# A change to a kernel

A Trainium2 kernel in raw Bass. Each change is traced through the code before it is run; then its result is given, and at the end why.

## The inputs

From the reference program:

~~~python
kernel_name = 'mk_decoder_preln_d1_seqx_r4_24f6f0'
~~~

The reference program's inputs, by name, type and shape:

~~~text
x: float32 [2, 1024, 256]
ctx_1024: float32 [2, 77, 256]
L0_attn_qkv_w: float32 [256, 768]
L0_attn_qkv_b: float32 [768]
L0_attn_out_w: float32 [256, 256]
L0_attn_out_b: float32 [256]
L0_attn_g_attn: float32 [256]
L0_attn_b_attn: float32 [256]
L0_attn_g1: float32 [256]
L0_attn_b1: float32 [256]
L0_attn_g2: float32 [256]
L0_attn_b2: float32 [256]
L0_attn_w_ctx: float32 [256, 256]
L0_attn_w_x: float32 [256, 256]
L0_attn_b_inl: float32 [256]
L0_attn_ff_w1: float32 [256, 1024]
L0_attn_ff_b1: float32 [1024]
L0_attn_ff_w2: float32 [1024, 256]
L0_attn_ff_b2: float32 [256]
L0_xattn_Wq: float32 [256, 256]
L0_xattn_bq: float32 [256]
L0_xattn_Wk: float32 [256, 256]
L0_xattn_bk: float32 [256]
L0_xattn_Wv: float32 [256, 256]
L0_xattn_bv: float32 [256]
L0_xattn_Wo: float32 [256, 256]
L0_xattn_bo: float32 [256]
L0_ffn_W_in: float32 [2040, 256]
L0_ffn_b_in: float32 [2040]
L0_ffn_W_out: float32 [256, 2040]
~~~

## The kernel

This version passes the check below. Parts that the changes do not touch are left out, as marked.

~~~python
from contextlib import ExitStack
import concourse.bass as bass
from concourse import mybir
F32 = mybir.dt.float32
F32R = mybir.dt.float32r
BF16 = mybir.dt.bfloat16
ALU = mybir.AluOpType
ACT = mybir.ActivationFunctionType
AX_X = mybir.AxisListType.X
P = 128
BATCH, SEQ, D = 2, 1024, 256
TOK = BATCH * SEQ
KT = D // P
CH = 512
NCH = TOK // CH
TPC = CH // P
HEADS, HD = 16, 16
# ... lines 18 to 21 left out
NITER, DT = 8, 0.1
# ... lines 23 to 29 left out
XROWS = 3 * 2 * HD
CK = BATCH * CTXP
EPS = 1e-5
SCALE = HD ** -0.5
LEAD = 8
LOW = -1e30
# ... lines 36 to 42 stand in the diff
QUADS = HT // 4
ITS = KT * BATCH
def layer(nc, a, out_t):
    r3 = nc.dram_tensor("r3", (ITS, HT, SEQ), F32).ap()
    xr3 = nc.dram_tensor("xr3", (BATCH * KT, HT, SEQ), F32).ap()
    ctx = ExitStack()
    with ctx:
# ... lines 50 to 55 left out
        def sem(name):
            return ctx.enter_context(nc.semaphore(name))
        psum = ctx.enter_context(nc.psum_tensor("psum", [P, 8, CH], F32))
        pflat = psum[:].rearrange("p b n -> p (b n)")
        def bank(i, n=CH):
            return psum[:, i, 0:n]
        def tok(t, k, c):
            return t[:, k, bass.ds(c * CH, CH)]
        vec = sb("vec", [P, NVEC])
        mean_w = sb("mean_w", [P, P])
        ident = sb("ident", [P, P])
        ident_b = sb("ident_b", [P, P], BF16)
        caus_f = sb("caus_f", [P, P])
        causal_b = sb("causal_b", [P, P], BF16)
        vbias = sb("vbias", [P, D])
        b1_scaled = sb("b1_scaled", [P, KT])
        res = sb("res", [P, KT, TOK])
        nrm, nrm_lo = with_low("nrm", [P, KT, TOK])
        stage = sb("stage", [P, QUADS, SEQ])
        sd = sb("sd", [P, 2, 2, TPC])
        rs = sb("rs", [P, 2, 2, TPC])
# ... lines 77 to 82 left out
        w3 = sb("w3", [P, KT, 3 * D], F32, s_w3)
        def v_(name, i=0, rows=P):
            at = VEC[name][0] + i
            return vec[0:rows, at:at + 1]
        values = wide[:].rearrange("p k t -> p (k t)").rearrange("p (i t f) -> p i t f", i=ITS, f=P)
        den = wide[:].rearrange("p k t -> p (k t)").rearrange("p (i n) -> p i n", i=ITS)
        scratch = wide
# ... lines 90 to 92 left out
        prob = sb("prob", [P, 2, 2, 2, CH], F32, s_self)
# ... lines 94 to 96 left out
        k1 = sb("k1", [P, 2, 4, SEQ], F32R, s_self)
        k2 = sb("k2", [P, 2, 2, 2, SEQ], F32R, s_self)
# ... lines 99 to 165 left out
        x_in = [sem(f"x_in{c}") for c in range(NCH)]
        c_in, w_in3, w_out3, w_late, x0_in, out_st = [
            sem(n) for n in ("c_in", "w_in3", "w_out3", "w_late", "x0_in", "out_st")]
        zeros_set, ones_set = sem("zeros_set"), sem("ones_set")
        wt_bias_in = sem("wt_bias_in")
        consts, wx01_ready = sem("consts"), sem("wx01_ready")
        class Norm:
            total, mean, d_ready, sq, sqs, var, sd, rs, bc = [
                sem(f"ln_{s}") for s in ("total", "mean", "d_ready", "sq", "sqs", "var", "sd", "rs", "bc")]
            def __init__(self, at, src, ready, per, d, bank, signals, gain=None, plus=0,
                         scratch=scratch):
                self.src, self.ready, self.per, self.plus, self.d = src, ready, per, plus, d
                self.bank, self.gain, self.scratch = bank, gain, scratch
                self.at = at * NCH
                self.out, self.scaled, self.hi = [sem(f"ln{at + 1}_{n}") if n in signals else None
                                                  for n in ("out", "scaled", "hi")]
            def square(self, c):
                return self.scratch[:, :, c % 2 * CH:(c % 2 + 1) * CH]
# ... lines 184 to 197 stand in the diff
            sem(n) for n in ("mx_ps", "mx_free", "mx_row", "mx_turned", "mx_neg")]
        st_ps, prob_ready, prob_masked, vq_ready, pv_ps, o_done = [
            sem(n) for n in ("st_ps", "prob_ready", "prob_masked", "vq_ready", "pv_ps", "o_done")]
        k1_first = sem("k1_first")
        k1_in, q2k2_in, neg_in, sum_in = [[sem(f"{n}{i}") for i in range(2)] for n in ("k1_in", "q2k2_in", "neg_in", "sum_in")]
        num_in = [[sem(f"num_in{b}{i}") for i in range(2)] for b in range(BATCH)]
        rec, rec_st = sem("rec"), sem("rec_st")
        den_in = [sem(f"den_in{b}") for b in range(BATCH)]
        xq_ps, xq_hi_s, xq_free, xk_ps, xk_hi_s, xk_free, xv_ps, xv_done = [
            sem(n) for n in ("xq_ps", "xq_hi_s", "xq_free", "xk_ps", "xk_hi_s", "xk_free", "xv_ps", "xv_done")]
        xk_in, xkeys = sem("xk_in"), sem("xkeys")
        xmx_ps, xmx_free, xst_ps, xprob_ready, xpv_ps, xo_done = [
            sem(n) for n in ("xmx_ps", "xmx_free", "xst_ps", "xprob_ready", "xpv_ps", "xo_done")]
        xq2_in = [sem(f"xq2_in{i}") for i in range(3)]
        xnum_in, xsum_in = [[sem(f"{n}{i}") for i in range(2)] for n in ("xnum_in", "xsum_in")]
        xrec, xrec_st, xden_in = sem("xrec"), sem("xrec_st"), sem("xden_in")
        attn_ready, op_ps, ctx_ready = sem("attn_ready"), sem("op_ps"), sem("ctx_ready")
        y_ready, z_ps, u_ready, lag_ready, c_ps, c_ready, z_set = [
            sem(n) for n in ("y_ready", "z_ps", "u_ready", "lag_ready", "c_ps", "c_ready", "z_set")]
        wff_in, wff_h, wff_l, ff1_ps, gelu, hid_h, hid_l, ff2_ps, x0_added = [sem(n) for n in (
            "wff_in", "wff_h", "wff_l", "ff1_ps", "gelu", "hid_h", "hid_l", "ff2_ps", "x0_added")]
        xattn_ready, xo_ps = sem("xattn_ready"), sem("xo_ps")
        lg_ps, silu_ready, dec_ready, cnt_ps, msk_ready, msk_h, msk_l, out_ps, tree_out, wt_h, wt_l = [
            sem(n) for n in ("lg_ps", "silu_ready", "dec_ready", "cnt_ps", "msk_ready", "msk_h", "msk_l", "out_ps",
                             "tree_out", "wt_h", "wt_l")]
        wt_in = [sem(f"wt_in{i}") for i in range(2)]
        def place(n):
            return n // 4, n // 2 % 2, n % 2
# ... lines 226 to 229 left out
        SUNITS = len(self_units)
        self_todo = [(1, u) for u in range(LEAD, SUNITS)] + [(2, u) for u in range(LEAD)]
        self_plan = [[] for _ in self_steps]
        for _at, _unit in enumerate(self_todo):
            done = [CH - st[2] + 64 for st in self_steps]
            step = next(i for i in range(SSTEPS) if (_at + 0.5) * sum(done) <= SUNITS * sum(done[:i + 1]))
            self_plan[step].append(_unit)
        def share(n, step, quarter):
            todo = self_plan[step]
            return [(n + d, u) for d, u in todo[len(todo) * quarter // 4:len(todo) * (quarter + 1) // 4]
                    if n + d < XQUADS]
# ... lines 241 to 247 stand in the diff
        def qk_tile_of(n, step):
            return QK_TILES[8 + 2 * (n - 1) + step - 4] if n in (1, 3) and 4 <= step < 8 else None
        bank_users = [(mx_free, u + 1) for u in range(SUNITS + 1)] + [(mx_neg, 1)] \
            + [(mx_free, SUNITS + u + 1) for u in range(1, LEAD)]
        unit_slot = {(0, u): u for u in range(SUNITS)}
        unit_slot.update({(1, u): SUNITS + u + (u > 0) for u in range(LEAD)})
        turn_slot, qk_slot = {0: SUNITS + 1}, {}
# ... lines 255 to 274 left out
        def cols_of(c):
            return slice(c * CH, (c + 1) * CH)
# ... lines 277 to 290 left out
        def hi_of(tree):
            return tree_w[tree][2]
        STEPS = TREES * NCH
# ... lines 294 to 300 stand in the diff
            return slice((u // 2) * CH, (u // 2 + 1) * CH)
        def state(n):
            return (nrm, act_u)[n % 2]
# ... lines 304 to 344 left out
        def flat(t):
            return t[:].rearrange("p k t -> p (k t)")
        block = ctx.enter_context(nc.Block())
# ... lines 348 to 357 stand in the diff
                    sp.wait_ge(mx_turned, n - 1)
                for h in range(4):
                    rows = slice(64 * qd + HD * h, 64 * qd + HD * h + HD)
                    sp.dma_start(k1[rows, qd, h, at].bitcast(F32), nat_hi[rows, 2 + m, at]).then_inc(done, 16)
            def load_q2k2(n):
                b, m, qd = place(n)
# ... lines 364 to 379 left out
            def pack_self(n):
                b, m, qd = place(n)
                sp.wait_ge(o_done, 2 * n + 2)
                sp.dma_start(sums[64 * qd:64 * qd + 64, 2 * b + m, :], stage[HD:P:32, qd, :]).then_inc(sum_in[qd], 16)
                for h in range(4):
                    sp.dma_start(nrm[64 * qd + HD * h:64 * qd + HD * h + HD, m, b * SEQ:(b + 1) * SEQ],
                                 stage[32 * h:32 * h + HD, qd, :]).then_inc(num_in[b][qd], 16)
            def spread_self(i):
                sp.wait_ge(rec, i + 1)
                sp.dma_start(r3[i].rearrange("h (s n) -> (h s) n", s=HD), recip[:, i, :]).then_inc(rec_st, 16)
                sp.wait_ge(vq_ready, 2 * i + 2)
                sp.wait_ge(rec_st, 16 * i + 16)
# ... lines 392 to 407 stand in the diff
            load_q2k2(1)
            for n in range(XQUADS):
                if n + 2 < XQUADS:
                    b, m, qd = place(n + 2)
                    sp.wait_ge(qk_hi, qk_at(2 * b + 1, 2 + m) + 1)
                    load_k1(n + 2, k1_in[qd], whole)
                if 2 <= n + 1 < XQUADS:
                    b, m, qd = place(n + 1)
                    sp.wait_ge(qk_lo, qk_at(2 * b + 1, m) + 1)
# ... lines 417 to 425 left out
            sp.wait_ge(attn_ready, NCH)
# ... lines 427 to 429 left out
            sp.dma_start(x0[:], a["xT"]).then_inc(x0_in, 16)
# ... lines 431 to 458 left out
            def pack_values(n):
                b, m, qd = cross(n)
                sp.wait_ge(xo_done, 2 * n + 2)
                for h in range(4):
                    sp.dma_start(quot_b[b][64 * qd + HD * h:64 * qd + HD * h + HD, 0, m, :],
                                 stage[32 * h:32 * h + HD, qd, :]).then_inc(xnum_in[qd], 16)
            load_neg(0)
            for n in range(XQUADS):
                if n + 1 < XQUADS:
                    load_neg(n + 1)
                if n + 2 < XQUADS:
                    b, m, qd = cross(n + 2)
                    sp.wait_ge(xq_free, 2 * (2 * b + 1) + m + 1)
                    if n == 0:
                        sp.wait_ge(ff1_ps, FT * NCH)
# ... lines 474 to 494 left out
            for c in range(NCH):
                sp.wait_ge(tree_out, c + 2)
                sp.dma_start(out_t[:, :, c * CH:(c + 1) * CH], res[:, :, c * CH:(c + 1) * CH]).then_inc(out_st, 16)
            sp.wait_ge(out_st, 16 * NCH)
        @block.gpsimd
# ... lines 500 to 517 stand in the diff
                pool.tensor_tensor(nat_lo[:, t, at].bitcast(F32R), nat_lo[:, t, at], nat_hi[:, t, at], ALU.subtract)\
                    .then_inc(qk_lo, 1)
            def copy_values(n):
                b, m, qd = place(n)
# ... lines 522 to 524 left out
                pool.tensor_tensor(vq[:, qd, :, :, 0:HD],
                                   values[:, 2 * b + m, :, 64 * qd:64 * qd + 64].rearrange("p t (h d) -> p t h d", h=4),
                                   vbias[:, at].rearrange("p (o h d) -> p o h d", o=1, h=4)
                                   .to_broadcast([P, SEQ // P, 4, HD]), ALU.add).then_inc(vq_ready, 1)
# ... lines 529 to 535 stand in the diff
                    if diag:
                        for p in range(2):
                            pool.wait_ge(prob_ready, 2 * (n * SSTEPS + s) + p + 1)
                            blk = prob[:, s % 2, p, :, q0:q0 + P]
                            pool.affine_select(out=blk, in_=blk, compare_op=ALU.is_ge, fill=0.0, base=0,
# ... lines 541 to 546 stand in the diff
            pool.wait_ge(w_out3, 48)
            pool.wait_ge(attn_ready, NCH)
            pool.tensor_scalar(wx01[:], w3[:, :, 2 * D:3 * D], DT * DT, None, ALU.mult).then_inc(wx01_ready, 1)
            pool.memset(xvq[:], 1.0).then_inc(zeros_set, 1)
            pool.wait_ge(zeros_set, 5)
            pool.memset(xk_raw[XROWS:XROWS + 2], 1.0).then_inc(zeros_set, 1)
            pool.wait_ge(zeros_set, 6)
# ... lines 554 to 569 left out
                ins = pool.tensor_scalar(kbd[:, h, :].rearrange("p (k n) -> p k n", k=KT), xk_hi, v_("hmask", h),
                                         None, ALU.mult)
            ins.then_inc(zeros_set, 1)
            pool.wait_ge(xk_in, 16 * 12)
            pool.wait_ge(zeros_set, 7)
# ... lines 575 to 580 left out
            def pack_sums(n):
                b, m, qd = cross(n)
                pool.wait_ge(xo_done, 2 * n + 2)
                pool.dma_start(xsums[64 * qd:64 * qd + 64, 2 * b + m, :], stage[HD:P:32, qd, :]).then_inc(xsum_in[qd], 16)
            def spread_cross(i):
                b, m = i // KT, i % KT
                pool.wait_ge(xrec, i + 1)
                pool.dma_start(xr3[i].rearrange("h (s n) -> (h s) n", s=HD), xrecip[:, i, :]).then_inc(xrec_st, 16)
# ... lines 589 to 604 left out
                split_weights(t)
            spread_cross(3)
            for t in range(4, TREES):
# ... lines 608 to 617 stand in the diff
                    if L.at + c >= 2:
                        act.wait_ge(L.sqs, L.at + c - 1)
                    act.activation(L.square(c), L.d[:, :, cols_of(c)], ACT.Square).then_inc(L.sq, 1)
                return chunk
            def deviation(L):
                def chunk(c):
                    act.wait_ge(L.var, L.at + c + 1)
                    if L.at + c >= 2:
                        act.wait_ge(L.rs, L.at + c - 1)
# ... lines 627 to 635 stand in the diff
                    act.activation(nrm[:, k, cols_of(c)], nrm[:, k, cols_of(c)], ACT.Identity, bias=v_("b_attn", k))\
                        .then_inc(ln1.out, 1)
            def qk_high(c, t):
                at = slice(c % 2 * CH, (c % 2 + 1) * CH)
                if c >= 2:
                    for qd in range(2):
                        act.wait_ge(q2k2_in[qd], 16 * 18 * (t % 2 + 1))
                act.wait_ge(qk_ps, qk_at(c, t) + 1)
                act.activation(nat_hi[:, t, at].bitcast(F32R), qk_bank(c, t), ACT.Identity, bias=v_("bqk", t))\
                    .then_inc(qk_hi, 1)
                act.activation(nat_lo[:, t, at].bitcast(F32), qk_bank(c, t), ACT.Identity, bias=v_("bqk", t))\
                    .then_inc(qk_raw, 1)
# ... lines 648 to 681 stand in the diff
                act.wait_ge(pv_ps, 2 * n + c + 1)
                if n >= 2 and c == 0:
                    last = n - 2
# ... lines 685 to 687 left out
            for n in range(XQUADS):
# ... lines 689 to 700 left out
                if n == 4:
                    act.wait_ge(qk_ps, len(QK_TILES))
                    for i, w in enumerate(("wo", "wctx", "wx")):
                        act.dma_start(w3[:, :, i * D:(i + 1) * D], a[w]).then_inc(w_out3, 16)
# ... lines 705 to 710 left out
            def first_state(c):
                for k in range(KT):
                    act.wait_ge(b1_set, 1)
                    act.wait_ge(ln2.scaled, 2 * c + k + 1)
                    act.activation(nrm[:, k, cols_of(c)], nrm[:, k, cols_of(c)], ACT.Identity,
                                   bias=b1_scaled[:, k:k + 1], scale=1 / (DT * DT)).then_inc(y_ready, 1)
# ... lines 717 to 748 left out
            def third_high(c):
                for k in range(KT):
                    act.wait_ge(ln3.scaled, 2 * c + k + 1)
                    act.activation(rounded(nrm_hi[:, c, k, :]), nrm[:, k, cols_of(c)], ACT.Identity,
                                   bias=v_("b2", k)).then_inc(ln3.hi, 1)
            def context_keys():
                act.wait_ge(xk_ps, KT)
                for m in range(KT):
                    act.activation(xk_hi[:, m, :].bitcast(F32R), context_bank(m), ACT.Identity,
                                   bias=v_("xbk", m)).then_inc(xk_hi_s, 1)
# ... lines 759 to 762 left out
            act.sem_inc(gelu, 4)
            act.sem_inc(ff2_ps, 1)
            deviation(ln3)(1)
            def xq_high(c, m):
                act.wait_ge(xq_ps, 2 * c + m + 1)
                act.wait_ge(x0_added, 2 * NCH)
                act.activation(rounded(xq_part(c, m, 0)), bank(xq_bank(c)), ACT.Identity, bias=v_("xbq", m))\
                    .then_inc(xq_hi_s, 1)
            for c in range(NCH):
                norm, nc = norm_beside(c)
                for m in range(FT + 1):
                    if m < FT:
# ... lines 775 to 777 left out
                        act.activation(hid[:, m, :], bank(ff1_bank(m)), ACT.Gelu, bias=v_("ffb1", m)).then_inc(gelu, 1)
# ... lines 779 to 831 left out
            def tree_high(c):
# ... lines 833 to 835 left out
                act.activation(rounded(tree_hi[:, c % 2]), nrm[:, :, cols_of(c)], ACT.Copy).then_inc(ln5.hi, 1)
# ... lines 837 to 839 left out
            def activate(st):
# ... lines 841 to 844 left out
                for half in range(2):
                    act.activation(silu[:, st.buf, half, :], bank(logit_bank(st.g, half)), ACT.Silu,
                                   bias=wt_bias[:, st.tree, half:half + 1]).then_inc(silu_ready, 1)
# ... lines 848 to 867 left out
        def _(dve):
            def total(L):
                def chunk(c):
                    dve.wait_ge(*((x_in[c], 16) if L.ready is None else (L.ready, L.per * (c + 1) + L.plus)))
                    if L.at + c >= 2:
                        dve.wait_ge(L.mean, L.at + c - 1)
# ... lines 874 to 876 left out
            def center(L):
                def chunk(c):
                    dve.wait_ge(L.mean, L.at + c + 1)
                    for k in range(KT):
                        dve.tensor_tensor(L.d[:, k, cols_of(c)], L.src[:, k, cols_of(c)], bank(L.bank(c)), ALU.subtract)\
                            .then_inc(L.d_ready, 1)
                return chunk
            def total_squares(L):
                def chunk(c):
                    dve.wait_ge(L.sq, L.at + c + 1)
                    if L.at + c >= 2:
                        dve.wait_ge(L.var, L.at + c - 1)
                    dve.tensor_tensor(L.sum_of(1, c), L.square(c)[:, 0], L.square(c)[:, 1], ALU.add).then_inc(L.sqs, 1)
                return chunk
            def invert(L):
                def chunk(c):
                    dve.wait_ge(L.sd, L.at + c + 1)
                    if L.at + c >= 2:
                        dve.wait_ge(L.bc, L.at + c - 1)
                    dve.reciprocal(rs[:, c % 2, 0, :], sd[:, c % 2, 0, :]).then_inc(L.rs, 1)
                return chunk
            def scale(L):
                def chunk(c):
                    dve.wait_ge(L.bc, L.at + c + 1)
                    for k in range(KT):
                        at, r = nrm[:, k, cols_of(c)], bank(L.bank(c))
                        if L.gain:
                            dve.scalar_tensor_tensor(at, at, v_(L.gain, k), r, ALU.mult, ALU.mult).then_inc(L.scaled, 1)
# ... lines 905 to 935 stand in the diff
                if u == 0 and n >= 1:
                    dve.wait_ge(mx_row, n)
                dve.tensor_reduce(part_max[:].rearrange("q (j p i) k -> q p j i k", j=2, p=2)[:, :, :, i, kt],
                                  bank(5 + unit_slot[n, u] % 3).rearrange("q (p j k) -> q p j k", p=2, j=2),
                                  AX_X, ALU.max).then_inc(mx_free, 1)
            def gather(n):
                dve.wait_ge(mx_free, (n + 1) * SUNITS)
# ... lines 943 to 951 left out
            def invert_sums(i):
                for qd in range(2):
                    dve.wait_ge(sum_in[qd], 16 * (i + 1))
                dve.reciprocal(recip[:, i, :], sums[:, i, :]).then_inc(rec, 1)
            def normalize(c):
# ... lines 957 to 959 left out
                    dve.wait_ge(num_in[b][qd], 16 * 4 * KT)
                num = nrm[:, :, cols_of(c)]
                dve.tensor_tensor(num, num, den[:, KT * b:KT * b + KT, at], ALU.mult).then_inc(attn_ready, 1)
# ... lines 963 to 997 stand in the diff
                if u == 0:
                    negate(0)
            for n in range(XQUADS):
                for k, (d, u) in enumerate(self_todo):
                    if n + d < XQUADS:
                        maximum(n + d, u)
                    if k == SUNITS // 2 and n >= 2 and n % 2 == 0:
                        invert_sums(n // 2 - 1)
                    if (d, u) == (1, SUNITS - 1) and n + 1 < XQUADS:
# ... lines 1007 to 1016 left out
            def add_attention(c):
                dve.wait_ge(ctx_ready, 2 * c + 2)
                at = cols_of(c)
                dve.tensor_tensor(res[:, :, at], attn_o[:, :, at], res[:, :, at], ALU.add).then_inc(res1, 1)
            skewed((normalize_late, 0), (scale(ln2), 5), (invert(ln2), 4), (total_squares(ln2), 3), (center(ln2), 2),
                   (add_attention, 1), (total(ln2), 1))
            def add_state(c):
                for m in range(KT):
                    dve.wait_ge(y_ready, UNITS * NITER + 2 * c + m + 1)
                    at = res[:, m, cols_of(c)]
                    dve.scalar_tensor_tensor(at, nrm[:, m, cols_of(c)], DT * DT, at, ALU.mult, ALU.add).then_inc(res2, 1)
# ... lines 1028 to 1032 left out
            def advance(n, u):
                now, nxt = state(n)[:, u % 2, unit_at(u)], state(n + 1)[:, u % 2, unit_at(u)]
                dve.wait_ge(u_ready, UNITS * n + u + 1)
                if n == 0:
                    dve.scalar_tensor_tensor(nxt, now, 1 - DT * DT, nxt, ALU.mult, ALU.add).then_inc(y_ready, 1)
# ... lines 1038 to 1041 left out
            def look_back(n, u):
                dve.wait_ge(y_ready, UNITS * (n + 1) + u + 1)
                dve.scalar_tensor_tensor(lag[:, u % 2, unit_at(u)], state(n + 1)[:, u % 2, unit_at(u)],
                                         -(2 - DT - DT * DT) / (1 - DT), state(n)[:, u % 2, unit_at(u)],
                                         ALU.mult, ALU.add).then_inc(lag_ready, 1)
# ... lines 1047 to 1050 left out
            def context_values():
# ... lines 1052 to 1055 left out
                for b in range(BATCH):
                    dve.wait_ge(xv_ps, b + 1)
                    dve.wait_ge(zeros_set, 5)
                    dve.tensor_tensor(xvq[0:CTX, b, :, 0:HD], bank(6 + b, D)[0:CTX].rearrange("p (h d) -> p h d", d=HD),
                                      xvbias[0:CTX, :].rearrange("p (h d) -> p h d", d=HD), ALU.add).then_inc(xv_done, 1)
# ... lines 1061 to 1086 left out
            dve.sem_inc(res4, 2)
# ... lines 1088 to 1152 left out
            def add_cross(c, m):
                dve.wait_ge(xo_ps, 2 * c + m + 1)
                at = res[:, m, cols_of(c)]
                dve.scalar_tensor_tensor(at, bank(xo_bank(c, m)), v_("xbo", m), at, ALU.add, ALU.add).then_inc(res5, 1)
            def invert_cross(i):
# ... lines 1158 to 1160 left out
                dve.reciprocal(xrecip[:, i, :], xsums[:, i, :]).then_inc(xrec, 1)
            def normalize_cross(c):
# ... lines 1163 to 1166 left out
                dve.tensor_tensor(num, num, den, ALU.mult).then_inc(xattn_ready, 1)
            def tree_low(c):
                dve.wait_ge(ln5.hi, c + 1)
                at = cols_of(c)
                dve.tensor_tensor(rounded(nrm_lo[:, :, at]), nrm[:, :, at], tree_hi[:, c % 2], ALU.subtract)\
                    .then_inc(ln5.scaled, 1)
# ... lines 1173 to 1222 left out
            dve.sem_inc(tree_out, 1)
# ... lines 1224 to 1230 left out
            def mask(st):
# ... lines 1232 to 1235 left out
                dve.scalar_tensor_tensor(masked[:, st.buf], psum[:, 4:6, :], 0.0, silu[:, st.buf],
                                         ALU.is_equal, ALU.mult).then_inc(msk_ready, 1)
# ... lines 1238 to 1240 left out
            def add_out(st):
# ... lines 1242 to 1244 left out
                dve.tensor_tensor(res[:, :, st.at], psum[:, 6:8, :], res[:, :, st.at], ALU.add).then_inc(tree_out, 1)
            def last_norm(g):
# ... lines 1247 to 1268 left out
                if g == 12:
                    center(ln5)(3)
# ... lines 1271 to 1274 left out
                if g == 16:
                    scale(ln5)(3)
                if g == 17:
                    tree_low(3)
# ... lines 1279 to 1285 stand in the diff
                    pe.matmul(bank(L.bank(c)), mean_w[:], L.sum_of(0, c), start=True, stop=True).then_inc(L.mean, 1)
                return chunk
            def variance(L):
                def chunk(c):
                    pe.wait_ge(L.sqs, L.at + c + 1)
                    for t in range(TPC):
                        mm = pe.matmul(bank(L.bank(c))[:, t:t + 1], L.sum_of(1, c)[:, t * P:(t + 1) * P],
                                       mean_w[:, 0:1], start=True, stop=True)
                    mm.then_inc(L.var, 1)
                return chunk
# ... lines 1296 to 1316 stand in the diff
                    mm = pe.matmul(qk_bank(c, t), w3[:, k, t * P:(t + 1) * P], nrm[:, k, cols_of(c)],
# ... lines 1318 to 1324 stand in the diff
                    for k in range(KT):
                        at = (2 * u + t) * P
                        mm = pe.matmul(bank(2 + u % 2)[:, t * D:(t + 1) * D], nrm[:, k, at:at + P],
                                       w3[:, k, 2 * D:3 * D], start=k == 0, stop=k == 1)
                mm.then_inc(v_ps, 1)
            def unit(n, u):
                b, m, qd = place(n)
                kt, i = self_units[u]
                at = unit_slot[n, u]
                pe.wait_ge(qk_hi, qk_at(2 * b + i // TPC, m) + 1)
                if n == 0 and u == 0:
                    pe.wait_ge(consts, 1)
                    pe.wait_ge(k1_first, 16 * 4)
                elif n == 0 and i == kt == TPC:
                    pe.wait_ge(k1_in[0], 16 * 4)
                elif u == 0:
                    pe.wait_ge(k1_in[qd], 16 * 4 * (n // 2 + 1))
                if at >= 3:
                    pe.wait_ge(*slot_free(at))
                else:
                    pe.wait_ge(qk_raw, at + 1)
                heads = bank(5 + at % 3).rearrange("q (h k) -> q h k", h=4)
                mm = pe.matmul(heads, rounded(nat_hi[:, m, i * P:(i + 1) * P]), k1[:, qd, :, kt * P:(kt + 1) * P],
                               start=True, stop=i != kt)
                if i == kt:
                    mm = pe.matmul(heads, ident_b[:],
                                   causal_b[:].rearrange("q (h k) -> q h k", h=1).to_broadcast([P, 4, P]),
                                   start=False, stop=True)
                mm.then_inc(mx_ps, 1)
            def turn(n):
                pe.wait_ge(mx_row, n + 1)
                pe.wait_ge(*slot_free(turn_slot[n]))
                pe.transpose(bank(5 + turn_slot[n] % 3, P)[0:32], row_max[:], ident[:]).then_inc(mx_turned, 1)
# ... lines 1358 to 1367 left out
            def weigh(n, s):
# ... lines 1369 to 1378 left out
                for h in range(4):
                    mm = pe.matmul(psum[32 * h:32 * h + 32, 4, q0:CH], vq[:, qd, kt, h, :],
                                   prob[:, s % 2, h // 2, h % 2, q0:CH], start=first, stop=last)
                if last:
                    mm.then_inc(pv_ps, 1)
            def ahead(n, s, quarter):
                for at, u in share(n, s, quarter):
                    unit(at, u)
                if turns_after(n, s, quarter):
# ... lines 1388 to 1420 stand in the diff
                unit(1, u)
            for n in range(XQUADS):
                b, m, qd = place(n)
                pe.wait_ge(q2k2_in[qd], 16 * 18 * (n // 2 + 1))
                pe.wait_ge(neg_in[qd], 16 * (n // 2 + 1))
                if n == 0:
                    pe.wait_ge(keys_one, 32)
                    pe.wait_ge(v_done, 8)
                    pe.wait_ge(qk_raw, 8)
# ... lines 1430 to 1455 left out
            def context_part(c):
                if c < 2:
                    pe.wait_ge(ctx_ready, 2 * c + 6)
                else:
                    pe.wait_ge(ln2.scaled, 2 * (c + 1))
# ... lines 1461 to 1475 left out
            def cross_unit(n, i):
# ... lines 1477 to 1482 left out
                else:
                    pe.wait_ge(gelu, FT * NCH + 4)
# ... lines 1485 to 1488 left out
            def cross_turn(n):
                at = slot_of(n, 8)
                pe.wait_ge(xmx_free, max(at - 1, slot_of(n, 7) + 1))
                pe.transpose(bank(slot_bank(at), P)[0:32], xrow_max[:, n % 2, :], ident[:]).then_inc(xmx_ps, 1)
# ... lines 1493 to 1666 left out
            def logits(st):
                if st.tree == 0:
                    pe.wait_ge(ln5.scaled, st.chunk + 1)
# ... lines 1670 to 1703 left out
            def last_norm(g):
# ... lines 1705 to 1712 left out
                if g == 6:
                    pe.wait_ge(res5, 2 * NCH)
# ... lines 1715 to 1729 left out
def kernel(**inp):
# ... lines 1731 to 1738 left out
    A, X, T = "L0_attn_", "L0_xattn_", "L0_ffn_"
# ... lines 1740 to 1747 left out
    sel = np.ones((P, 2 * P), np.float32)
    sel[:, :INNER], sel[:, P:] = turn[:, :INNER], turn[:, INNER:]
    qkv_b = f[A + "qkv_b"]
    vec = {"bqk": cols(qkv_b[:2 * D]), "bo": cols(f[A + "out_b"]), "binl": cols(f[A + "b_inl"]),
# ... lines 1752 to 1757 stand in the diff
    for n in ("g_attn", "b_attn", "g1", "b1", "g2", "b2"):
        vec[n] = cols(f[A + n])
    win = f[T + "W_in"].reshape(TREES, NODES, KT, P).transpose(0, 3, 2, 1)
    wout = f[T + "W_out"].T.reshape(TREES, NODES, D)
    wt = np.zeros((TREES, P, WT), np.float32)
    wtb = np.ones((P, TREES, 2), np.float32)
# ... lines 1764 to 1769 left out
    arrays = {
        "xT": tiles(f["x"].reshape(TOK, D).T),
# ... lines 1772 to 1775 left out
        "wqkv": tiles(f[A + "qkv_w"]),
        "vbias": np.tile(qkv_b[None, 2 * D:], (P, 1)),
# ... lines 1778 to 1793 left out
~~~

## The check

Each version is built for the chip and then run in the instruction-level simulator with its race detector on. The run must end, and the outputs must be finite and agree with the reference within bounds. A version can fail by a data race, a semaphore race, a deadlock, NaN or inf, wrong values, a read of memory that it has not written, or a refusal by the build. The simulator fills memory that was never written with NaN and refuses most reads of bytes that still belong to an earlier tile.

## Change 1, to the kernel above

~~~diff
--- before.py
+++ after.py
@@ -36,7 +36,7 @@
 VEC = {}
 for _name, _n in [("bqk", 4), ("g_attn", 2), ("b_attn", 2), ("bo", 2), ("g1", 2), ("b1", 2), ("binl", 2),
                   ("g2", 2), ("b2", 2), ("ffb1", FT), ("ffb2", 2), ("xbq", 2), ("xbk", 2), ("xbo", 2),
-                  ("eps", 1), ("hmask", P // HD), ("jmask", 2)]:
+                  ("eps", 1), ("eps_twice", 1), ("hmask", P // HD), ("jmask", 2)]:
     VEC[_name] = (sum(n for _, n in VEC.values()), _n)
 NVEC = sum(n for _, n in VEC.values())
 HT = P // HD
@@ -184,14 +184,14 @@
             def sum_of(self, what, c):
                 return self.scratch[:, what, (2 + c % 2) * CH:(3 + c % 2) * CH]
         res1, res2, res4, res5 = sem("res1"), sem("res2"), sem("res4"), sem("res5")
-        ln1 = Norm(0, nrm, None, 0, res, lambda c: c, ("out", "scaled"))
+        ln1 = Norm(0, nrm, None, 0, res, lambda c: (0, 1, 4, 1)[c], ("out", "scaled"),
+                   scratch=prob[:].rearrange("p a b c n -> p (a b c n)").rearrange("p (k t) -> p k t", k=KT))
         ln2 = Norm(1, res, res1, 1, nrm, lambda c: (5, 6, 4, 7)[c], ("scaled",), "g1",
                    scratch=scratch2)
         ln3 = Norm(2, res, res2, 2, nrm, lambda c: (0, 5, 6, 7)[c], ("out", "scaled", "hi"), "g2")
         ln4 = Norm(3, res, res4, 2, nrm, lambda c: 6 + c % 2, ("out",), plus=2)
         ln5 = Norm(4, res, res5, 2, nrm, lambda c: (7, 5, 3, 3)[c], ("out", "scaled", "hi"))
-        rs2, r1sq, v2, sd2, xl_ready, b1_set = [
-            sem(n) for n in ("rs2", "r1sq", "v2", "sd2", "xl_ready", "b1_set")]
+        xl_bc, xl_scaled, b1_set, mean_in = [sem(n) for n in ("xl_bc", "xl_scaled", "b1_set", "mean_in")]
         qk_ps, qk_hi, qk_raw, qk_lo, v_ps, v_done, keys_one = [
             sem(n) for n in ("qk_ps", "qk_hi", "qk_raw", "qk_lo", "v_ps", "v_done", "keys_one")]
         mx_ps, mx_free, mx_row, mx_turned, mx_neg = [
@@ -241,7 +241,7 @@
         def turns_after(n, step, quarter):
             todo = self_plan[step]
             return n + 1 < XQUADS and (2, 1) in todo[len(todo) * quarter // 4:len(todo) * (quarter + 1) // 4]
-        QK_TILES = [(c, t) for c in range(2) for t in (2, 0, 3, 1)] \
+        QK_TILES = [(0, 2), (0, 0), (1, 2), (1, 0), (0, 3), (0, 1), (1, 3), (1, 1)] \
             + [(c, t) for m in range(KT) for c in (2, 3) for t in (2 + m, m)]
         def qk_at(c, t):
             return QK_TILES.index((c, t))
@@ -294,7 +294,7 @@
         by_batch = [range(b * NCH // BATCH, (b + 1) * NCH // BATCH) for b in range(BATCH)]
         def qk_bank(c, t):
             if c < 2:
-                return bank((5, 6, 7, 0, 1, 0, 1, 0)[qk_at(c, t)])
+                return bank((5, 6, 7, 0, 0, 1, 0, 1)[qk_at(c, t)])
             return bank(5 + qk_slot[c, t] % 3)
         UNITS = 2 * NCH
         def unit_at(u):
@@ -348,10 +348,9 @@
         @block.sync
         def _(sp):
             for c in range(NCH):
+                sp.dma_start(nrm[:, :, c * CH:(c + 1) * CH], a["xT"][:, :, c * CH:(c + 1) * CH]).then_inc(x_in[c], 16)
                 if c == 1:
-                    sp.wait_ge(c_in, 16 * 4)
-                sp.dma_start(nrm[:, :, c * CH:(c + 1) * CH], a["xT"][:, :, c * CH:(c + 1) * CH]).then_inc(x_in[c], 16)
-            sp.dma_start(w3[:], a["wqkv"]).then_inc(w_in3, 16)
+                    sp.dma_start(w3[:], a["wqkv"]).then_inc(w_in3, 16)
             def load_k1(n, done, at):
                 b, m, qd = place(n)
                 if n >= 2:
@@ -392,16 +391,17 @@
                 sp.dma_start(den[:, i, :], r3[i].rearrange("h (u n) -> h u n", u=1).to_broadcast([HT, HD, SEQ]))\
                     .then_inc(den_in[i // KT], 16)
             whole = slice(0, SEQ)
-            sp.wait_ge(ones_set, 1)
-            for j in range(2):
-                sp.dma_start(k2[XROWS + j:XROWS + j + 1, :, :, 1 - j, :].rearrange("r a p n -> r (a p) n").bitcast(F32),
-                             k1[0:1, 1, :, :].bitcast(F32)).then_inc(keys_one, 16)
+            sp.wait_ge(zeros_set, 1)
             sp.wait_ge(qk_hi, qk_at(0, 2) + 1)
             load_k1(0, k1_first, slice(0, CH))
             sp.wait_ge(qk_hi, qk_at(1, 2) + 1)
             load_k1(0, k1_in[0], slice(CH, SEQ))
             load_k1(1, k1_in[1], whole)
-            sp.wait_ge(consts, 1)
+            sp.wait_ge(ones_set, 1)
+            for j in range(2):
+                sp.dma_start(k2[XROWS + j:XROWS + j + 1, :, :, 1 - j, :].rearrange("r a p n -> r (a p) n").bitcast(F32),
+                             k1[0:1, 1, :, :].bitcast(F32)).then_inc(keys_one, 16)
+            sp.wait_ge(zeros_set, 4)
             sp.wait_ge(qk_lo, qk_at(1, 0) + 1)
             load_q2k2(0)
             load_neg_max(0)
@@ -500,18 +500,18 @@
         def _(pool):
             pool.memset(part_max[:], -3e38)
             pool.memset(k1[:].bitcast(F32), 0.0).then_inc(zeros_set, 1)
+            pool.wait_ge(c_in, 16 * 3)
+            pool.tensor_copy(ident_b[:], ident[:])
+            pool.tensor_copy(causal_b[:], caus_f[:])
+            pool.sem_inc(consts, 1)
             pool.memset(k2[:].bitcast(F32), 0.0).then_inc(zeros_set, 1)
             pool.wait_ge(zeros_set, 2)
             pool.memset(k2[XROWS:XROWS + 2].bitcast(F32), 1.0).then_inc(ones_set, 1)
             pool.wait_ge(ones_set, 1)
-            pool.wait_ge(c_in, 16 * 4)
-            pool.tensor_copy(ident_b[:], ident[:])
-            pool.tensor_copy(causal_b[:], caus_f[:])
             pool.memset(vq[:], 1.0).then_inc(zeros_set, 1)
             pool.wait_ge(zeros_set, 3)
             pool.memset(q2[XROWS:P].bitcast(F32), 0.0).then_inc(zeros_set, 1)
             pool.wait_ge(zeros_set, 4)
-            pool.sem_inc(consts, 1)
             def qk_low(c, t):
                 pool.wait_ge(qk_raw, qk_at(c, t) + 1)
                 at = slice(c % 2 * CH, (c % 2 + 1) * CH)
@@ -529,7 +529,7 @@
             for c, t in QK_TILES[:8]:
                 qk_low(c, t)
             pool.wait_ge(w_in3, 32)
-            pool.wait_ge(v_done, 8)
+            pool.wait_ge(v_done, 4)
             copy_values(0)
             for n in range(XQUADS):
                 for s, (c, kt, q0, diag, first, last) in enumerate(self_steps):
@@ -541,6 +541,7 @@
                                                pattern=[[0, 2], [1, P]], channel_multiplier=-1)\
                                 .then_inc(prob_masked, 1)
                     if s == 4 and n + 1 < XQUADS:
+                        pool.wait_ge(v_done, 4 * place(n + 1)[0] + 4)
                         copy_values(n + 1)
                     if qk_tile_of(n, s):
                         qk_low(*qk_tile_of(n, s))
@@ -608,10 +609,11 @@
                 split_weights(t)
         @block.scalar
         def _(act):
-            for t, n in ((vec[:], "vec"), (ident[:], "ident"), (caus_f[:], "causal"), (mean_w[:], "mean_w")):
+            act.dma_start(mean_w[:], a["mean_w"]).then_inc(mean_in, 16)
+            for t, n in ((vec[:], "vec"), (ident[:], "ident"), (caus_f[:], "causal")):
                 act.dma_start(t, a[n]).then_inc(c_in, 16)
             act.dma_start(vbias[:], a["vbias"]).then_inc(w_in3, 16)
-            act.wait_ge(c_in, 64)
+            act.wait_ge(c_in, 48)
             def square(L):
                 def chunk(c):
                     act.wait_ge(L.d_ready, 2 * (L.at + c) + 2)
@@ -627,9 +629,12 @@
                     act.activation(sd[:, c % 2, 0, :], bank(L.bank(c), TPC), ACT.Sqrt, bias=v_("eps"))\
                         .then_inc(L.sd, 1)
                 return chunk
-            def second_deviation(c):
-                act.wait_ge(v2, c + 1)
-                act.activation(sd[:, c % 2, 1, :], sd[:, c % 2, 1, :], ACT.Sqrt, bias=v_("eps")).then_inc(sd2, 1)
+            def both_deviations(c):
+                act.wait_ge(ln1.var, c + 1)
+                if c >= 2:
+                    act.wait_ge(ln1.rs, c - 1)
+                act.activation(sd[:, c % 2, 1, :], bank(ln1.bank(c), TPC), ACT.Sqrt, bias=v_("eps_twice"), scale=1 + EPS)
+                act.activation(sd[:, c % 2, 0, :], bank(ln1.bank(c), TPC), ACT.Sqrt, bias=v_("eps")).then_inc(ln1.sd, 1)
             def first_bias(c):
                 for k in range(KT):
                     act.wait_ge(ln1.scaled, 2 * c + k + 1)
@@ -648,34 +653,32 @@
             def keep_values(u):
                 b, tt = u // 4, 2 * (u % 4)
                 act.wait_ge(v_ps, u + 1)
-                act.wait_ge(ln1.var, NCH)
                 act.activation(values[:, 2 * b:2 * b + 2, tt:tt + 2, :],
                                bank(2 + u % 2).rearrange("p (t k f) -> p k t f", t=2, k=KT), ACT.Copy).then_inc(v_done, 1)
+            act.activation(sd[:, 0, 0, 0:1], v_("eps"), ACT.Sqrt)
             square(ln1)(0)
-            deviation(ln1)(0)
+            both_deviations(0)
             square(ln1)(1)
-            second_deviation(0)
-            deviation(ln1)(1)
-            second_deviation(1)
+            both_deviations(1)
             first_bias(0)
             square(ln1)(2)
             qk_high(0, 2)
+            qk_high(0, 0)
             first_bias(1)
-            deviation(ln1)(2)
-            qk_high(0, 0)
+            both_deviations(2)
+            qk_high(1, 2)
+            qk_high(1, 0)
+            first_bias(2)
             square(ln1)(3)
-            second_deviation(2)
-            qk_high(0, 3)
-            qk_high(0, 1)
-            qk_high(1, 2)
-            deviation(ln1)(3)
-            qk_high(1, 0)
-            second_deviation(3)
-            first_bias(2)
-            qk_high(1, 3)
-            qk_high(1, 1)
+            keep_values(0)
+            both_deviations(3)
+            keep_values(1)
+            keep_values(2)
             first_bias(3)
-            for u in range(8):
+            keep_values(3)
+            for c, t in QK_TILES[4:8]:
+                qk_high(c, t)
+            for u in range(4, 8):
                 keep_values(u)
             def read_out(n, c):
                 b, m, qd = place(n)
@@ -905,31 +908,25 @@
                         else:
                             dve.tensor_tensor(at, at, r, ALU.mult).then_inc(L.out, 1)
                 return chunk
-            dve.wait_ge(c_in, 64)
-            dve.tensor_scalar(b1_scaled[:], vec[:, VEC["b1"][0]:VEC["b1"][0] + KT], 1 / (DT * DT), None, ALU.mult)\
-                .then_inc(b1_set, 1)
-            def invert_first(c):
-                r, r2 = rs[:, c % 2, 0, :], rs[:, c % 2, 1, :]
+            def scale_bias():
+                dve.wait_ge(c_in, 48)
+                dve.tensor_scalar(b1_scaled[:], vec[:, VEC["b1"][0]:VEC["b1"][0] + KT], 1 / (DT * DT), None, ALU.mult)\
+                    .then_inc(b1_set, 1)
+            def invert_both(c):
                 dve.wait_ge(ln1.sd, c + 1)
                 if c >= 2:
-                    dve.wait_ge(ln1.bc, c - 1)
-                dve.reciprocal(r, sd[:, c % 2, 0, :]).then_inc(xl_ready, 1)
-                dve.wait_ge(xl_ready, c + 1)
-                dve.tensor_tensor(r2, r, r, ALU.mult).then_inc(r1sq, 1)
-                dve.wait_ge(r1sq, c + 1)
-                dve.tensor_tensor(sd[:, c % 2, 1, :], r2, bank(ln1.bank(c), TPC), ALU.mult).then_inc(v2, 1)
-            def invert_second(c):
-                dve.wait_ge(sd2, c + 1)
-                dve.reciprocal(rs[:, c % 2, 1, :], sd[:, c % 2, 1, :]).then_inc(ln1.rs, 1)
+                    dve.wait_ge(xl_bc, c - 1)
+                dve.reciprocal(rs[:, c % 2], sd[:, c % 2]).then_inc(ln1.rs, 1)
             def scale_twice(c):
                 dve.wait_ge(ln1.bc, c + 1)
                 for k in range(KT):
+                    dve.scalar_tensor_tensor(nrm[:, k, cols_of(c)], res[:, k, cols_of(c)], v_("g_attn", k),
+                                             bank(ln1.bank(c)), ALU.mult, ALU.mult).then_inc(ln1.scaled, 1)
+            def scale_once(c):
+                dve.wait_ge(xl_bc, c + 1)
+                for k in range(KT):
                     at = res[:, k, cols_of(c)]
-                    dve.tensor_tensor(at, at, bank(ln1.bank(c)), ALU.mult).then_inc(rs2, 1)
-                dve.wait_ge(rs2, 2 * c + 2)
-                for k in range(KT):
-                    dve.scalar_tensor_tensor(nrm[:, k, cols_of(c)], res[:, k, cols_of(c)], v_("g_attn", k), bank(4),
-                                             ALU.mult, ALU.mult).then_inc(ln1.scaled, 1)
+                    dve.tensor_tensor(at, at, bank(ln1.bank(c)), ALU.mult).then_inc(xl_scaled, 1)
             def maximum(n, u):
                 kt, i = self_units[u]
                 dve.wait_ge(mx_ps, n * SUNITS + u + 1)
@@ -963,35 +960,37 @@
             total(ln1)(0)
             center(ln1)(0)
             total(ln1)(1)
+            scale_bias()
             total_squares(ln1)(0)
             center(ln1)(1)
-            invert_first(0)
+            invert_both(0)
             total_squares(ln1)(1)
-            invert_second(0)
-            invert_first(1)
+            scale_twice(0)
+            invert_both(1)
             total(ln1)(2)
-            scale_twice(0)
-            invert_second(1)
+            scale_once(0)
+            scale_twice(1)
             center(ln1)(2)
-            scale_twice(1)
             total_squares(ln1)(2)
+            scale_once(1)
+            invert_both(2)
             total(ln1)(3)
-            invert_first(2)
-            center(ln1)(3)
+            scale_twice(2)
             dve.wait_ge(consts, 1)
             for u in range(SUNITS):
                 maximum(0, u)
-                if u == 1:
-                    invert_second(2)
+                if u == 0:
+                    scale_once(2)
+                if u == 2:
+                    center(ln1)(3)
+                if u == 4:
                     total_squares(ln1)(3)
-                if u == 3:
-                    scale_twice(2)
-                if u == 5:
-                    invert_first(3)
+                if u == 6:
+                    invert_both(3)
                 if u == 8:
-                    invert_second(3)
+                    scale_twice(3)
                 if u == 10:
-                    scale_twice(3)
+                    scale_once(3)
             gather(0)
             for u in range(LEAD):
                 maximum(1, u)
@@ -1279,7 +1278,7 @@
             tree_steps(decisions, mask, add_out, last_norm)
         @block.tensor
         def _(pe):
-            pe.wait_ge(c_in, 64)
+            pe.wait_ge(mean_in, 16)
             def mean(L):
                 def chunk(c):
                     pe.wait_ge(L.total, L.at + c + 1)
@@ -1296,21 +1295,27 @@
             def spread_out(L):
                 def chunk(c):
                     pe.wait_ge(L.rs, L.at + c + 1)
-                    if L is ln1 and c >= 1:
-                        pe.wait_ge(L.scaled, 2 * c)
-                    for i in range(2 if L is ln1 else 1):
-                        for t in range(TPC):
-                            mm = pe.matmul(bank((L.bank(c), 4)[i])[:, t * P:(t + 1) * P],
-                                           rs[:, c % 2, i, t:t + 1].to_broadcast([P, P]), ident[:],
-                                           start=True, stop=True)
-                    mm.then_inc(L.bc, 1)
+                    spread(rs[:, c % 2, 0], L.bank(c)).then_inc(L.bc, 1)
                 return chunk
+            def spread(columns, at):
+                for t in range(TPC):
+                    mm = pe.matmul(bank(at)[:, t * P:(t + 1) * P], columns[:, t:t + 1].to_broadcast([P, P]), ident[:],
+                                   start=True, stop=True)
+                return mm
+            def spread_twice(c):
+                pe.wait_ge(ln1.rs, c + 1)
+                spread(rs[:, c % 2, 1], ln1.bank(c)).then_inc(ln1.bc, 1)
+            def spread_once(c):
+                pe.wait_ge(ln1.scaled, 2 * c + 2)
+                spread(rs[:, c % 2, 0], ln1.bank(c)).then_inc(xl_bc, 1)
             def qk_projection(c, t):
                 pe.wait_ge(w_in3, 32)
                 pe.wait_ge(ln1.out, 2 * c + 2)
                 if c < 2:
-                    if qk_at(c, t) > 4:
-                        pe.wait_ge(qk_raw, qk_at(c, t) - 1)
+                    if qk_at(c, t) >= 3:
+                        sem_of, value = [(xl_scaled, 2), (qk_raw, 4), (xl_scaled, 8), (qk_raw, 5),
+                                         (qk_raw, 6)][qk_at(c, t) - 3]
+                        pe.wait_ge(sem_of, value)
                 else:
                     pe.wait_ge(*slot_free(qk_slot[c, t]))
                 for k in range(KT):
@@ -1318,7 +1323,7 @@
                                    start=k == 0, stop=k == 1)
                 mm.then_inc(qk_ps, 1)
             def values_of(u):
-                pe.wait_ge(ln1.out, 2 * NCH)
+                pe.wait_ge(ln1.out, 2 * (u // 2) + 2)
                 if u >= 2:
                     pe.wait_ge(v_done, u - 1)
                 for t in range(2):
@@ -1388,33 +1393,45 @@
                     turn(n + 1)
             mean(ln1)(0)
             mean(ln1)(1)
+            pe.wait_ge(c_in, 48)
             variance(ln1)(0)
+            spread_twice(0)
             variance(ln1)(1)
-            spread_out(ln1)(0)
             mean(ln1)(2)
-            spread_out(ln1)(1)
+            spread_twice(1)
+            spread_once(0)
             qk_projection(0, 2)
             qk_projection(0, 0)
+            spread_once(1)
             variance(ln1)(2)
-            qk_projection(0, 3)
-            mean(ln1)(3)
-            qk_projection(0, 1)
             qk_projection(1, 2)
-            unit(0, 0)
-            unit(0, 1)
             qk_projection(1, 0)
-            spread_out(ln1)(2)
-            variance(ln1)(3)
-            for u in range(2, 6):
+            spread_twice(2)
+            for u in range(SUNITS):
                 unit(0, u)
-            qk_projection(1, 3)
-            qk_projection(1, 1)
-            for u in range(6, SUNITS):
-                unit(0, u)
+                if u == 1:
+                    spread_once(2)
+                if u == 2:
+                    pe.wait_ge(xl_scaled, 4)
+                    mean(ln1)(3)
+                if u == 4:
+                    values_of(0)
+                if u == 5:
+                    variance(ln1)(3)
+                if u == 7:
+                    values_of(1)
                 if u == 9:
-                    spread_out(ln1)(3)
-                if u % 3 == 2 and u // 3 in range(4, 12):
-                    values_of(u // 3 - 4)
+                    spread_twice(3)
+                if u == 10:
+                    values_of(2)
+                if u == 12:
+                    spread_once(3)
+                if u == 13:
+                    values_of(3)
+                if u >= 15 and u % 3 == 0 and u < 27:
+                    qk_projection(*QK_TILES[4 + (u - 15) // 3])
+                if u in (27, 29, 31, 33):
+                    values_of(4 + (u - 27) // 2)
             for u in range(LEAD):
                 if u == 1:
                     turn(0)
@@ -1752,6 +1769,7 @@
            "ffb1": cols(f[A + "ff_b1"]), "ffb2": cols(f[A + "ff_b2"]), "xbq": cols(f[X + "bq"]),
            "xbk": cols(f[X + "bk"]), "xbo": cols(f[X + "bo"]),
            "eps": np.full((P, 1), EPS, np.float32),
+           "eps_twice": np.full((P, 1), EPS * EPS, np.float32),
            "hmask": np.arange(P)[:, None] // HD == np.arange(P // HD)[None],
            "jmask": np.where(np.arange(P)[:, None] < XROWS, np.arange(P)[:, None] // HD % 2,
                              np.arange(P)[:, None] - XROWS) == np.arange(2)[None]}
~~~

### Trace

1. Hunks in order.
- `VEC`: new column `eps_twice`, filled by the host in the last hunk.
- `ln1`: banks become (0,1,4,1); scratch moves to `prob`.
- Semaphores: `rs2, r1sq, v2, sd2, xl_ready` go; `xl_bc, xl_scaled, mean_in` come.
- `QK_TILES`, `qk_bank`: new order, banks (5,6,7,0,0,1,0,1).
- Sync: `w3` load moves up; the `keys_one` copies move below the `load_k1` calls; new waits `zeros_set` 1 and 4.
- GpSimd: the `ident_b`/`causal_b` copies and `pool.sem_inc(consts, 1)` move up between the `k1` and `k2` memsets; `v_done` waits change.
- Scalar: `mean_w` on `mean_in`, `c_in` total 48, `both_deviations`, a warm-up `Sqrt` into `sd`, new order.
- Vector: `scale_bias`, `invert_both`, `scale_twice`, `scale_once`, new order.
- Tensor: `spread*`, new `qk_projection` waits, `values_of` wait, new order.

2. DMA counts. `c_in` now has three DMAs, 48, and all four waiters use 48. `mean_in` has one DMA and `pe.wait_ge(mean_in, 16)`. `w_in3` keeps `w3` and `vbias` until its waits at 32. The counts agree.

3. `consts`. The GpSimd stream before the change:
`tensor_copy(ident_b)`, `tensor_copy(causal_b)`, `memset(vq).then_inc(zeros_set, 1)`, `wait_ge(zeros_set, 3)`, `memset(q2).then_inc`, `wait_ge(zeros_set, 4)`, `sem_inc(consts, 1)`.
There the bare increment stood behind waits on engine-attached increments of later instructions. After the change:
`pool.wait_ge(c_in, 16 * 3)`, `tensor_copy(ident_b[:], ident[:])`, `tensor_copy(causal_b[:], caus_f[:])`, `pool.sem_inc(consts, 1)`.
Neither copy carries `then_inc`, and no wait stands between them and the increment. Does `consts >= 1` still mean the copies are done? The Trainium skill, "PSUM — Partial Sum Buffer", states that sequencer-only instructions such as semaphore operations wait only for earlier instructions to be dispatched, and that only an increment attached to the engine instruction fires on completion. So `consts` can reach 1 with both copies, and the earlier memsets, in flight.

4. Readers behind `consts`. TensorE `unit(0, 0)`: `pe.wait_ge(consts, 1)`, then for `i == kt` the matmul reads `ident_b[:]` and `causal_b[:]`. `self_units` is left out; the first diagonal unit comes at the latest at `i == kt == TPC`, which the printed code names. VectorE: `dve.wait_ge(consts, 1)`, then `maximum(0, u)` writes `part_max`, which `pool.memset(part_max[:], -3e38)` wrote with no increment.
Is there another path from GpSimd to these accesses? `unit(0, 0)` also waits `qk_hi`, `qk_raw >= 1` (ScalarE, no GpSimd ancestor) and `k1_first >= 64`. The `k1_first` DMAs follow `sp.wait_ge(zeros_set, 1)`, the increment on the `k1` memset. That memset is issued after the `part_max` memset, so at best it covers `part_max`. It is issued before both copies, so it says nothing about them. `k1_in[0]` follows the same wait only; `ones_set` and `zeros_set >= 4` stand later on the sync queue, after `load_k1(1, ...)`. `qk_lo` gates `load_q2k2(0)`, which TensorE meets only in the later `for n in range(XQUADS)` loop. The GpSimd writes of `ident_b` and `causal_b` and the TensorE reads in the first diagonal unit have no completion edge: a data race, independent of timing.

5. Warm-up `act.activation(sd[:, 0, 0, 0:1], v_("eps"), ACT.Sqrt)`. It follows `act.wait_ge(c_in, 48)`, so `vec` is loaded. `both_deviations(0)` overwrites the same element. Between them stands `square(ln1)(0).then_inc(L.sq, 1)`, then `sqs`, then `var`, and `act.wait_ge(ln1.var, 1)` closes the chain through a later ScalarE instruction's completion.

6. `both_deviations`/`invert_both`. Only the second activation increments `ln1.sd`; both are on ScalarE, listed as strict FIFO, and write different columns. Reuse of `sd` at c=2,3 waits `ln1.rs >= 1, 2`. Reuse of `rs` waits `xl_bc >= c - 1`, raised by `spread_once`, the later of the two TensorE readers. Value: 1/sqrt((1+eps)v + eps²) equals r1·r2 with r1² = 1/(v+eps) and r2² = 1/(v·r1² + eps), since (v+eps)(v/(v+eps)+eps) = v + eps·v + eps². The arithmetic matches.

7. `scale_twice` reads `res`, `scale_once` overwrites it on the same engine. `scale_once(c)` waits `xl_bc >= c+1`, from `spread_once(c)`, which waits `ln1.scaled >= 2c+2`. That same wait guards the bank overwrite.

8. Banks 0, 1, 4.
- Bank 0: tile 3 `(1,0)` waits `xl_scaled >= 2`, after `scale_once(0)`. Tile 4 waits `qk_raw >= 4`, tile 3's last read. Tile 6 waits `qk_raw >= 5`.
- Bank 1: `mean(3)` waits `xl_scaled >= 4`; tile 5 waits `xl_scaled >= 8`; tile 7 waits `qk_raw >= 6`.
- Bank 4: chunk 2 only; `scale_once(2)` precedes the `maximum` calls after `maximum(0, 0)`, and TensorE later waits on those through `mx_free`.
- Banks 5, 6, 7: tiles 0 to 2, then units 0 to 2 wait `qk_raw >= at + 1`.
Each overwrite has its wait.

9. Scratch. `prob` holds 2·2·2·512 = 4096 floats, viewed as [2, 2048]; `square` uses columns 0 to 1023 and `sum_of` 1024 to 2047, in bounds. `values` in `wide` no longer shares bytes with the `ln1` scratch, which accounts for the dropped `ln1.var` wait. The later writers of `prob` are left out.

10. Values. `values_of(u)` reads tokens 256u to 256u+255, chunk `u // 2`, and waits `ln1.out >= 2(u//2)+2`. `copy_values(0)` needs batch 0, u = 0 to 3, `v_done >= 4`; batch 1 waits 8. The `keys_one` copies read `k1[0:1, 1]`, while `load_k1(1)` writes rows 64 and up of that slice, and `load_k1(0)` writes `qd = 0`: disjoint.

11. Cycles in the interleave, taking the streams together.
- TensorE `qk_projection(1, 2)` needs `first_bias(1)`, which follows `qk_high(0, 0)` and needs `scale_twice(1)`, itself needing `spread_twice(1)`, issued earlier.
- `spread_twice(2)` needs `invert_both(2)`, then `both_deviations(2)`, then `variance(2)`, issued before.
- `spread_once(2)` at u=1 needs `scale_twice(2)`, before the `maximum` loop. VectorE `scale_once(2)` follows `maximum(0,0)`; units 0, 1 need no `mx_free`.
- `center(3)` after `maximum(0,2)` needs `mean(3)` at u=2. Unit 5 needs `mx_free >= 3`; `variance(3)` after it needs `total_squares(3)`, after `maximum(0,4)`, available.
- `invert_both(3)` after `maximum(0,6)` needs `both_deviations(3)`, behind `keep_values(0)`, with `values_of(0)` at u=4. Unit 9 needs `mx_free >= 7`, given.
- `scale_twice(3)` after `maximum(0,8)` needs `spread_twice(3)` after unit 9. `values_of(2)` at u=10 needs `v_done >= 1`. `scale_once(3)` after `maximum(0,10)` needs `spread_once(3)` after unit 12, which needs `mx_free >= 10`, given.
- `values_of(3)` needs `v_done >= 2`, from `keep_values(1)`.
No cycle appears. The four late projections need u up to 24 and `values_of(7)` u=33, which fits a causal 8×8 count of 36 units.

12. Weighing. Counts, banks, arithmetic and the interleave close. The open finding is steps 3 and 4: `pool.sem_inc(consts, 1)` lost the waits that made it a completion signal, so the first diagonal `unit(0, u)` reads `ident_b` and `causal_b` with no order against the GpSimd copies. The missing edge exists on every schedule. `consts` has one increment and waits at 1, so a semaphore race ranks below it. The forecast is a data race at that matmul.

Verdict before the run: it fails with a data race (chance of passing: 14 in 100).

### Result

The version failed with a data race.

~~~text
RaceCondition: Single-core race (core 0)
READ(causal_b) without proper synchronization with prior op WRITE(causal_b) which is Pool instruction #8, but this READ is only synchronized with Pool instructions through #6.
Prior Instruction I-539 :  PL TensorCopy out=[dt.bfloat16@causal_b_set:[[128, 128], [1, 128]]] in=[dt.float32@caus_f_set:[[128, 128], [1, 128]]] 
Current Instruction I-4549 :  PE Matmult out=[dt.float32@psum_set+2560:[[4096, 128], [1, 512]]] in=[dt.bfloat16@causal_b_set:[[128, 128], [0, 4], [1, 128]], dt.bfloat16@ident_b_set:[[128, 128], [1, 128]]] start_tensor_calc=False stop_tensor_calc=True tile_size=(128, 128) tile_position=(0, 0)  update:S[mx_ps]++1
~~~

## Trying a fix

Steps 3 and 4 found this fault: I-539, Pool instruction #8, is the `causal_b` copy, and I-4549 is the diagonal matmul, ordered only through #6. The repair needs a completion edge; an increment on the last copy also covers the earlier `ident_b` copy.

~~~diff
--- before.py
+++ after.py
@@ -503,6 +503,5 @@
             pool.wait_ge(c_in, 16 * 3)
             pool.tensor_copy(ident_b[:], ident[:])
-            pool.tensor_copy(causal_b[:], caus_f[:])
-            pool.sem_inc(consts, 1)
+            pool.tensor_copy(causal_b[:], caus_f[:]).then_inc(consts, 1)
             pool.memset(k2[:].bitcast(F32), 0.0).then_inc(zeros_set, 1)
             pool.wait_ge(zeros_set, 2)
~~~

The single increment of `consts` now fires when the `causal_b` copy completes, which each core reaches only after its share of the `ident_b` copy and both earlier memsets. TensorE and VectorE still wait for 1, so no count changes, and the early position stays. The copies wait only on `c_in`, so no new cycle arises. A fault hidden behind this one, for instance in the left-out later users of `prob`, remains the main risk. Chance of passing: 86 in 100.

The patched version passed the check.

The pass confirms in the simulator, not on a chip, that the completion of the `causal_b` copy supplies the missing order. The patch cures the fault: `consts` keeps one increment, its early place and its waits at 1, and nothing of the change is given up. The message showed that the `causal_b` copy needed the edge; that the one increment also covers `ident_b` rests on each core of the Pool engine finishing its share of the earlier copy first.

## Why change 1 failed

The rule that decides the case comes from the Trainium skill, "PSUM — Partial Sum Buffer": an increment on a sequencer-only instruction is by itself, with no covering wait in front of it, not a completion signal; it can be attached to the engine instruction or put on a drain, which the "only" of step 3 leaves out.

Before the change, `pool.wait_ge(zeros_set, 4)` stood in front of the bare increment, and its count needs the `vq` and `q2` memsets, issued after the copies.

By that rule the order is missing on a chip as well; whether timing hides this there is not run.

The trace in hindsight. Steps 3 and 4 decided it, and both hold.

Step 4 rested on the left-out `self_units` for the first diagonal unit. The message's output offset, 2560 = 5 × 512, is bank 5, so that unit is likely unit 0. Step 11 rested on the left-out `slot_free` for `mx_free >= 3, 7, 10`, and its count of 36 units is likely, not printed. The last sentence of step 9 is false in part: `pool.affine_select(out=blk, in_=blk, ...)` is a printed later writer of `prob`, behind `prob_ready`; the code that raises `prob_ready` is left out.

The patched version touches only `consts`, so its pass agrees, in the simulator only, with the findings on counts, banks, arithmetic and the interleave. Because the increment sits on an instruction issued after the `part_max` memset, it also settles step 4's doubt about the VectorE write of `part_max`. The message names `causal_b` alone; the race on `ident_b` follows from the same lines but was not reported.

To carry over. When a bare `sem_inc`, or a wait in front of it, is moved in a raw Bass engine stream, check whether it still stands behind a wait on a `then_inc` of the writes it announces or, for compute writes, of a later compute instruction on that engine; for compute writes an increment on a drain serves as well. If not, follow every waiter to its first read or write of those buffers and look for another completion edge.
